# A change to a kernel

A Trainium2 kernel in raw Bass for eight cores. Each change is traced through the code before it is run; then its result is given, and at the end why.

## The inputs

From the reference program:

~~~python
kernel_name = 'mk_metaformer_d1_conv_nchw384_898b98'
~~~

The reference program's inputs, by name, type and shape, before any split over the cores:

~~~text
x: float32 [4, 384, 64, 64]
L0_conv_ln_w: float32 [96]
L0_conv_ln_b: float32 [96]
L0_conv_w_qkv: float32 [128, 96]
L0_conv_bn1_g: float32 [128]
L0_conv_bn1_b: float32 [128]
L0_conv_bn1_m: float32 [128]
L0_conv_bn1_v: float32 [128]
L0_conv_w_proj: float32 [384, 384]
L0_conv_bn2_g: float32 [384]
L0_conv_bn2_b: float32 [384]
L0_conv_bn2_m: float32 [384]
L0_conv_bn2_v: float32 [384]
L0_ffn_c_fc_1: float32 [1536, 32]
L0_ffn_c_fc_2: float32 [1, 12]
L0_ffn_c_proj_1: float32 [32, 1536]
L0_ffn_c_proj_2: float32 [12, 1]
~~~

## The kernel

This version passes the check below. Parts that the changes do not touch are left out, as marked.

~~~python
from contextlib import ExitStack
from itertools import chain
import numpy as np
import concourse.bass as bass
from concourse import mybir
F32, F16, BF16 = mybir.dt.float32, mybir.dt.float16, mybir.dt.bfloat16
ALU = mybir.AluOpType
ACT = mybir.ActivationFunctionType
AX = mybir.AxisListType
ds = bass.ds
B, C, H, W = 4, 384, 64, 64
N = H * W
# ... lines 13 to 15 left out
P = 128
PD, QK = 96, 16
QKV = 2 * QK + PD
KT = C // P
CH = 512
NCH = N // CH
NG = OWN // CH
TPC = CH // P
SKIP = C - PD
NT = N // P
DFF, DR, DB = 1536, 32, 12
JT = DFF // P
# ... lines 28 to 31 left out
KPU = 2
NU = NT // KPU
# ... lines 34 to 41 left out
SCALE = QK ** -0.5
EXP_SHIFT = 10 / SCALE
FULL = (6, 12, 14)
POOL_LOW = tuple(i for i in range(NU) if i not in FULL)
NMX = TPC * NCH
HALF = NU // 2
SEGS = 2 * NG
# ... lines 49 to 60 left out
FINISH_STEPS = 4
SKIP_RELU_AT, SKIP_HIGH_AT = ((8, 9, 11, 12), (1, 4, 7, 10)), (13, 12)
LOW_SKIP_AT = 13
SHIFT_RESIDUAL_AT = {(3, 1): 0, (3, 5): 1, (3, 11): 2}
# ... lines 65 to 94 stand in the diff
    return 6 + s % 2
SHIFT_COL = 400
def unit_no(g, i):
    return g * NU + i - HALF
def unit_at(n):
    return divmod(n + HALF, NU)
UNITS = NG * NU - HALF
def low_no(gq, i):
    return sum(unit_no(g, j) >= 0 and (g, j) <= (gq, i) for g in range(gq + 1) for j in POOL_LOW)
def slot_before(gq, i):
    g, j = (gq, i - RING) if i >= RING else (gq - 1, i - RING + NU)
    return (g, j) if g >= 0 and unit_no(g, j) >= 0 else None
def max_tiles_at(n):
    s, u = 1 + n // HALF, n % HALF
    tiles = []
    for seg in (s + 1, s + 2):
        if 2 <= seg < SEGS:
# ... lines 112 to 116 left out
            first = sum(quotas[:at]) + (MAX_AHEAD if seg == 2 else 0)
            tiles += [(seg, idx) for idx in range(first, first + quotas[at])]
    return tiles
assert sorted(tile for n in range(UNITS) for tile in max_tiles_at(n)) == [
    (seg, idx) for seg in range(2, SEGS) for idx in range(MAX_AHEAD if seg == 2 else 0, SEG_MAX)]
def max_tile_of(seg, idx):
    t, c = divmod(idx, EARLY_CHUNKS)
# ... lines 124 to 126 left out
assert all(kt // TPC < EARLY_CHUNKS or kt // TPC >= NCH - 2 for i in FULL for kt in (KPU * i, KPU * i + 1))
def build(nc, A):
    ctx = ExitStack()
    with ctx:
        def sb(name, shape, dt=F32):
            return ctx.enter_context(nc.sbuf_tensor(name, shape, dt))
        def sem(name):
            return ctx.enter_context(nc.semaphore(name))
# ... lines 135 to 142 left out
        wp_hi = sb("wp_hi", [P, KT, C], F16)
        wp_lo = sb("wp_lo", [P, KT, C], F16)
        wp_raw = sb("wp_raw", [P, KT, C])
        fc_raw = sb("fc_raw", [P, DFF])
        fc1 = sb("fc1", [3 * DR, DFF], F16)
        p1t = sb("p1t", [P, JT, DR])
        p2_row = sb("p2_row", [P, C])
        sum_parts = sb("sum_parts", [P, DR])
        fold = sb("fold", [P, C])
        gelu_scale = sb("gelu_scale", [P, 1])
        binv_row = sb("binv_row", [P, C])
        p2_parts = binv_row
        shift_row = sb("shift_row", [P, C])
        tops = sb("tops", [P, 4])
        top = sb("top", [P, 8])
        col_scale = sb("col_scale", [P, KT])
# ... lines 159 to 163 left out
        xm_hi = sb("xm_hi", [P, NG * TPC, C], F16)
        xm_lo = sb("xm_lo", [P, NG * TPC, C], F16)
        xtok = sb("xtok", [P, NCH, TPC, C])
        wide = sb("wide", [P, N])
        xch = wide[0:PD, :]
# ... lines 169 to 175 stand in the diff
        p_lo = pool32[:, 6144:8192].bitcast(F16).rearrange("p (r n) -> p r n", r=RING)
        gel = pool32[:, 0:JT * CH].rearrange("p (j n) -> p j n", j=JT)
        spread = pool32[:, JT * CH:JT * CH + TPC * C].rearrange("p (t c) -> p t c", t=TPC)
        early_p = pool32[:, 6144:8192].rearrange("p (r n) -> p r n", r=EARLY_RING)
# ... lines 180 to 203 left out
        ur = sb("ur", [P, TPC, DR])
        uf = sb("uf", [P, 2, TPC, DR])
        us = sb("us", [P, 2, TPC, 3 * DR], F16)
        uc = sb("uc", [3 * DR, 2, CH], F16)
        ztok = sb("ztok", [P, 2, TPC, DR])
# ... lines 209 to 211 left out
        bn2 = sb("bn2", [P, 2, KT])
# ... lines 213 to 216 left out
        raw_f = wp_lo[:, :, :].rearrange("p k c -> p (k c)").bitcast(F32)[:, 0:C]
        diag_bn = wp_hi[:, :, :].rearrange("p k c -> p (k c)").bitcast(F32)[:, 0:C].rearrange("p (k n) -> p k n", k=KT)
        bn_mean = xm_hi[:, (NG - 1) * TPC:NG * TPC, :].rearrange("p t c -> p (t c)").bitcast(F32)[:, 0:C]
# ... lines 220 to 222 left out
        ps = ctx.enter_context(nc.psum_tensor("ps", [P, 8, 512], F32))
        def bank16(b, dt):
            return ps[:, b, :].bitcast(dt)
        def full_values(kt):
            return vq[:, value_slot(kt // TPC), kt % TPC, 2 * QK:QKV + 1]
        def acc_tile(s, t):
            return ps[:, acc_bank(s), t * (PD + 1):(t + 1) * (PD + 1)]
        def acc_values(s):
            return ps[:, acc_bank(s), 0:TPC * (PD + 1)].rearrange("p (t n) -> p t n", t=TPC)
        def shift_bank(s):
            return SECOND_SHIFT_BANK if s == 1 else acc_bank(s)
        def shift_of(s, n):
            return ps[:, shift_bank(s), SHIFT_COL + n * TPC:SHIFT_COL + (n + 1) * TPC]
# ... lines 236 to 246 left out
        fc_high = sem("fc_high")
        shift_step = sem("shift_step")
        mean_scaled = sem("mean_scaled")
        wp_ready = sem("wp_ready")
        shift_added = [sem(f"shift_added{q}") for q in range(NG)]
        p2_ready = sem("p2_ready")
# ... lines 253 to 291 left out
        half_kept = sem("half_kept")
        halves_joined = sem("halves_joined")
        rows_ready = sem("rows_ready")
        rows_copied = sem("rows_copied")
# ... lines 296 to 300 left out
        xt_ready = sem("xt_ready")
        xt_copied = sem("xt_copied")
        y_ready = sem("y_ready")
        x1_ready = sem("x1_ready")
# ... lines 305 to 310 left out
        u_split = sem("u_split")
        ut_ready = sem("ut_ready")
        ut_copied = sem("ut_copied")
        h_ready = sem("h_ready")
        g_ready = sem("g_ready")
        z_ready = sem("z_ready")
        z_copied = sem("z_copied")
        down_done = sem("down_done")
        zt_ready = sem("zt_ready")
        zt_copied = sem("zt_copied")
        result_ready = sem("result_ready")
        spread_pool = sem("spread_pool")
        out_dve = sem("out_dve")
        out_pool = sem("out_pool")
        stored = sem("stored")
        xtok_v = A["xtok"].rearrange("(t p) c -> p t c", p=P)
# ... lines 327 to 329 left out
        def _(sp):
            sp.dma_start(raw_qkv[:, :], A["w_qkv"]).then_inc(qkv_loaded, 16)
            sp.dma_start(ln[:, :], A["ln"].partition_broadcast(P)).then_inc(qkv_loaded, 16)
            for t in range(TPC):
                sp.dma_start(xtok[:, 0, t, :], xtok_v[:, t, :]).then_inc(first_arrived[t], 16)
            for j in range(NCH):
                sp.dma_start(xch[:, ds(j * CH, CH)], A["x"][:, ds(j * CH, CH)]).then_inc(x_arrived[j], 16)
                if j >= 1:
                    sp.dma_start(xtok[:, j, :, :], xtok_v[:, j * TPC:(j + 1) * TPC, :]).then_inc(x_arrived[j], 16)
# ... lines 339 to 344 left out
            loads = [
                (bn_mean, A["bn2_m"].partition_broadcast(P)), (shift_row[:, :], A["bn2_b"].partition_broadcast(P)),
                (sum_parts[:, :], A["sum_parts"]), (p2_row[:, :], A["p2_row"].partition_broadcast(P)),
                (fold[:, :], A["c2_row"].partition_broadcast(P)),
                (fc_raw[0:DR, :], A["fc1_t"]), (fc_raw[DR:2 * DR, :], A["fc1_t"]), (fc_raw[2 * DR:3 * DR, :], A["fc1_t"]),
                (p1t[:, 0:JT // 2, :], A["proj1_t"][0:DFF // 2].rearrange("(j p) a -> p j a", p=P)),
                (p1t[:, JT // 2:, :], A["proj1_t"][DFF // 2:].rearrange("(j p) a -> p j a", p=P)),
            ]
            assert (len(scale_loads), len(scale_loads) + len(loads)) == (N_SCALE_LOADS, N_LOADS)
            with nc.allow_non_contiguous_dma(reason="small vectors, once"):
                for dst, src in scale_loads:
# ... lines 356 to 362 stand in the diff
                    sp.wait_ge(out_dve, (q + 1 - RESULTS_POOL) * TPC)
                sp.dma_start(out_v[:, q * TPC:(q + 1) * TPC, :], xtok[:, q, :, :]).then_inc(stored, 16)
            for t in range(TPC):
                sp.wait_ge(out_dve, (NG - 1 - RESULTS_POOL) * TPC + t + 1)
                sp.dma_start(out_v[:, (NG - 1) * TPC + t, :], xtok[:, NG - 1, t, :]).then_inc(stored, 16)
            sp.wait_ge(stored, 16 * (NG - 1 + TPC))
        @block.tensor
        def _(pe):
            mm = pe.matmul
            def set_up_qkv():
                pe.wait_ge(w1_ready, 1)
                pe.transpose(ps[0:PD, SET_UP_BANK, 0:P], w1, ident[:, :])
                mm(ps[0:PD, SET_UP_BANK, P:P + 1], ident[:, 2 * QK:], sc[:, 3:4], start=True, stop=True)
                mm(ps[:, ROW_BANK, 0:P], ones[:, :], diag[:, :], start=True, stop=True).then_inc(set_pe, 1)
            def set_up_scales():
                pe.wait_ge(tau_ready, 1)
                pe.wait_ge(qkv_scaled, NCH - 1)
                for k in range(KT):
                    mm(ps[:, SCALE_BANK, k * P:(k + 1) * P], ones[:, :], diag_bn[:, k, :], start=True, stop=True)
                pe.transpose(ps[0:4, SCALE_BANK, SCALE_COL:SCALE_COL + P], tops[:, :], ident[:, :]).then_inc(set_pe, 1)
            def set_up_tops():
                pe.wait_ge(tops_ready, 1)
                pe.wait_ge(half_kept, 1)
                pe.wait_ge(rows_copied, 3)
                mm(ps[:, TOPS_BANK, 0:4], ones[0:4, :], diag_top, start=True, stop=True).then_inc(set_pe, 1)
            def qkv_products(j):
# ... lines 389 to 391 left out
                for t in range(TPC):
                    last = mm(ps[:, j % 2, t * QKV:(t + 1) * QKV], xch[:, j * CH + t * P:j * CH + (t + 1) * P], w_qkv[:, :],
                              start=True, stop=True)
                last.then_inc(qkv_ready, 1)
            def turn_stacks(j):
# ... lines 397 to 403 left out
                bk = bank16(2, BF16)
                for t in range(TPC):
                    last = pe.transpose(bk[0:NROW, t * P:(t + 1) * P], stk[:, j % 2, t, 0:NROW], ident_b[:, :])
                    if j < NG:
                        last = pe.transpose(bk[0:NSTK, CH + t * P:CH + (t + 1) * P], stk[:, j % 2, t, P:P + NSTK],
                                            ident_b[:, :])
                last.then_inc(stk_turned, 1)
            def max_tile(seg, idx):
# ... lines 412 to 414 left out
                mm(ps[:, MAX_BANKS[n % 2], :], qs[0:NSTK, ds(seg // 2 * CH + t * P, P)], ks[0:NSTK, c * CH:(c + 1) * CH],
                   start=True, stop=True).then_inc(mx_ready, 1)
            def first_max_tile(c, t):
# ... lines 418 to 421 left out
                mm(ps[:, MAX_BANKS[n % 2], :], qs[0:NSTK, t * P:(t + 1) * P], ks[0:NSTK, ds(c * CH, CH)],
                   start=True, stop=True).then_inc(mx_ready, 1)
            def max_rows(seg):
# ... lines 425 to 427 left out
                elif seg >= 2:
                    pe.wait_ge(half_kept, seg // 2)
# ... lines 430 to 432 left out
            def early_scores(kt):
                pe.wait_ge(rows_copied, 1)
                if kt >= 2:
                    pe.wait_ge(early_exp, kt - 1)
                mm(ps[:, EARLY_BANKS[kt % 2], :], ks[0:NROW, kt * P:(kt + 1) * P], qb[0:NROW, :],
                   start=True, stop=True).then_inc(early_scored, 1)
            def early_values(kt):
# ... lines 440 to 442 left out
                for t in range(TPC):
                    last = mm(acc_tile(0, t), early_p[:, kt % EARLY_RING, t * P:(t + 1) * P], full_values(kt),
                              start=(kt == 0 and t == 0), stop=(kt == EARLY_TILES - 1), skip_group_check=True)
                last.then_inc(early_summed, 1)
            def scores(n):
                g, i = unit_at(n)
                pe.wait_ge(rows_copied, 2 + n // HALF)
# ... lines 450 to 453 left out
                elif n == 1:
                    pe.wait_ge(early_exp, EARLY_TILES)
                for h in range(KPU):
                    kt = KPU * i + h
                    last = mm(ps[:, 2 * (i % 2) + h, :], ks[0:NROW, kt * P:(kt + 1) * P], qs[0:NROW, ds(g * CH, CH)],
                              start=True, stop=True)
                last.then_inc(st_ready, 1)
            def values(n, between):
# ... lines 462 to 467 left out
                if n % HALF == 0:
                    if s == 1:
                        pe.wait_ge(early_exp, EARLY_TILES)
                    elif s % 2 == 0:
                        pe.wait_ge(half_kept, g)
# ... lines 473 to 478 stand in the diff
                    kt = KPU * i + h
                    for t in range(TPC):
                        acc = acc_tile(s, t)
                        at = h * CH + t * P
                        first, final = n % HALF == 0 and h == 0 and t == 0, n % HALF == HALF - 1 and h == KPU - 1
                        if i in FULL:
                            last = mm(acc, p32[:, i % RING, at:at + P], full_values(kt),
                                      start=first, stop=final, skip_group_check=True)
                        else:
                            mm(acc, p_hi[:, i % RING, at:at + P], vs[:, kt, 0:PD + 1],
                               start=first, stop=False, skip_group_check=True)
                            mm(acc[:, 0:PD], p_hi[:, i % RING, at:at + P], vs[:, kt, VLO:VP],
                               start=False, stop=False, skip_group_check=True)
                            last = mm(acc, p_lo[:, i % RING, at:at + P], vs[:, kt, 0:PD + 1],
                                      start=False, stop=final, skip_group_check=True)
                last.then_inc(pv_done, 1)
            def unit(n, products):
                g, i = unit_at(n)
                s, u = 1 + n // HALF, n % HALF
                tiles = max_tiles_at(n)
                def next_max():
                    if tiles:
# ... lines 501 to 516 stand in the diff
                    for _ in range(EARLY_PRODUCTS):
                        next(products, None)
                if u == ROWS_AT and s + 1 < SEGS:
                    max_rows(s + 1)
            def turn_input(q, k, bank):
                if k == 0:
                    pe.wait_ge(post, (q + 1) * FINISH_STEPS)
# ... lines 524 to 534 stand in the diff
                    for t in range(TPC):
                        last = pe.transpose(bk[:, part * CH + t * P:part * CH + (t + 1) * P],
                                            src[:, q * TPC + t, k * P:(k + 1) * P], ident_h[:, :])
                last.then_inc(xt_ready, 1)
# ... lines 539 to 553 stand in the diff
                            last.then_inc(y_ready, 1)
# ... lines 555 to 608 stand in the diff
                    if q < NG:
                        up(q, j)
                    if n in LAST_TURN_AT:
                        turn_input(NG - 1, LAST_TURN_AT.index(n), TURN_BANK)
# ... lines 613 to 623 stand in the diff
            def phase_a():
                set_up_qkv()
                pe.wait_ge(w_qkv_ready, 1)
                qkv_products(0)
# ... lines 628 to 669 left out
                max_tile(2, 1)
                early_values(15)
                scores(1)
                max_tile(2, 2)
                max_tile(2, 3)
                scores(2)
            def phase_b():
                products = project(0)
                for n in range(UNITS):
                    unit(n, products)
            phase_a()
            phase_b()
            phase_c()
        @block.scalar
        def _(act):
            qkv_loads = [(bn1[:, :], A["bn1"]), (ident[:, :], A["ident"])]
            assert len(qkv_loads) + 2 == N_QKV_LOADS
# ... lines 687 to 693 stand in the diff
                act.activation(bias_qkv[:, :], ps[:, ROW_BANK, 0:P], ACT.Copy).then_inc(bias_ready, 1)
            def scale_qkv(j):
                s = value_slot(j)
                act.wait_ge(qkv_ready, j + 1)
# ... lines 698 to 703 left out
                for t in range(TPC):
                    last = act.activation(vq[:, s, t, 0:QKV], ps[:, j % 2, t * QKV:(t + 1) * QKV], ACT.Copy,
                                          scale=rstd[:, j, 1, t:t + 1])
                last.then_inc(qkv_scaled, 1)
                act.wait_ge(qkv_scaled, j + 1)
                act.activation(vs[:, ds(j * TPC, TPC), 0:PD], vq[:, s, :, 2 * QK:QKV], ACT.Copy).then_inc(v_hi, 1)
            def skip_tile(q, t):
# ... lines 711 to 714 left out
                last = act.activation(skip[:, t, :], xtok[:, q, t, PD:C], ACT.Relu,
                                      bias=skip_b[:, q, t:t + 1], scale=skip_s[:, q, t:t + 1])
                if t == TPC - 1:
                    last.then_inc(skip_f, 1)
            def skip_high(q):
# ... lines 720 to 722 left out
                act.activation(xm_hi[:, ds(q * TPC, TPC), PD:C], skip[:, :, :], ACT.Copy).then_inc(skip_hi, 1)
            def early_exponentials(kt):
# ... lines 725 to 727 left out
                act.activation(early_p[:, kt % EARLY_RING, :], ps[:, EARLY_BANKS[kt % 2], :], ACT.Exp,
                               scale=SCALE).then_inc(early_exp, 1)
            def stack_k(j):
# ... lines 731 to 734 left out
                for lo, n in ((0, 3), (3, 2), (5, 1)):
                    last = act.activation(stk[:, s, :, lo * QK:(lo + n) * QK].rearrange("p t (l c) -> p t l c", l=n),
                                          parts[:, s, :, 0:n, QK:2 * QK], ACT.Copy)
                last.then_inc(k_stacked, 1)
            def stack_q(j):
                s = j % 2
                for part, (lo, n) in enumerate(((0, 3), (3, 2), (5, 1))):
                    last = act.activation(stk[:, s, :, P + lo * QK:P + (lo + n) * QK].rearrange("p t (l c) -> p t l c", l=n),
                                          parts[:, s, :, part:part + 1, 0:QK].to_broadcast([P, TPC, n, QK]), ACT.Copy)
                last.then_inc(q_stacked, 1)
            def copy_stacks(j):
                act.wait_ge(stk_turned, j + 1)
                src = bank16(2, BF16)
                last = act.activation(ks[0:NROW, ds(j * CH, CH)], src[0:NROW, 0:CH], ACT.Copy)
                if j < NG:
                    last = act.activation(qs[0:NSTK, ds(j * CH, CH)], src[0:NSTK, CH:2 * CH], ACT.Copy)
                last.then_inc(stk_copied, 1)
                if j == 0:
                    act.wait_ge(stk_copied, 1)
                    act.activation(qb[0:NSTK, :], qs[0:NSTK, 0:CH], ACT.Copy)
            def exponentials(gq, i):
                n = unit_no(gq, i)
                scores = ps[:, 2 * (i % 2):2 * (i % 2) + 2, :]
                before = slot_before(gq, i)
# ... lines 759 to 761 left out
                if i in POOL_LOW:
                    act.activation(p_hi[:, i % RING, :].rearrange("p (h n) -> p h n", h=KPU), scores, ACT.Exp,
                                   scale=SCALE).then_inc(high_act, 1)
                if before and before[1] in POOL_LOW:
                    act.wait_ge(low_pool, low_no(*before))
                act.activation(p32[:, i % RING, :].rearrange("p (h n) -> p h n", h=KPU), scores, ACT.Exp,
                               scale=SCALE).then_inc(exp_done, 1)
            def half_factor(g):
                act.wait_ge(factor_ready, g + 1)
                if g >= 1:
                    act.wait_ge(half_kept, g)
                act.activation(factor[:, :], factor_log[:, :], ACT.Exp, scale=SCALE).then_inc(factor_done, 1)
            def unit(n):
# ... lines 775 to 778 left out
                if i in SKIP_RELU_AT[g > 0]:
                    skip_tile(g, SKIP_RELU_AT[g > 0].index(i))
                if i == SKIP_HIGH_AT[g > 0]:
                    skip_high(g)
                if (g, i) == WP_HIGH_AT:
                    act.wait_ge(wp_scaled, 1)
                    act.activation(wp_hi[:, :, :], wp_raw[:, :, :], ACT.Copy, scale=top[:, 5:6]).then_inc(wp_high, 1)
                if (g, i) == FC_HIGH_AT:
                    act.activation(fc1[:, :], fc_raw[0:3 * DR, :], ACT.Copy, scale=top[0:3 * DR, 7:8]).then_inc(fc_high, 1)
                if (g, i) == FOLD_SCALE_AT:
# ... lines 789 to 821 stand in the diff
            scale_qkv(0)
            for j in range(EARLY_CHUNKS):
                stack_k(j)
                stack_q(j)
# ... lines 826 to 853 left out
            for n in range(UNITS):
                unit(n)
            act.activation(table[:, :], ones[:, 0:1], ACT.Gelu)
            phase_c()
        @block.vector
        def _(v):
# ... lines 860 to 864 left out
            def set_up_identities():
                link(v.tensor_copy(ident_h[:, :], ident[:, :]))
                link(v.tensor_copy(ident_b[:, :], ident[:, :]))
                v.sem_inc(identities_ready, 1)
# ... lines 869 to 874 left out
            def center_qkv():
                v.wait_ge(qkv_loaded, 16 * N_QKV_LOADS)
                link(v.tensor_scalar(bvar[:, 0:1], bn1[:, 3:4], BN_EPS, None, ALU.add))
                v.sem_inc(bn_var_ready, 1)
# ... lines 879 to 886 left out
            def set_up_qkv():
# ... lines 888 to 898 left out
                v.sem_inc(w1_ready, 1)
            def copy_column():
                v.wait_ge(w_qkv_ready, 1)
                link(v.tensor_copy(col_scale[0:PD, 0:1], ps[0:PD, SET_UP_BANK, P:P + 1]))
# ... lines 903 to 905 left out
            def set_up_scales():
# ... lines 907 to 917 left out
                v.sem_inc(tau_ready, 1)
            def set_up_tops():
# ... lines 920 to 923 left out
                v.sem_inc(tops_ready, 1)
            def set_up_bounds():
# ... lines 926 to 933 left out
                v.sem_inc(set_up, 1)
            def late_set_up(at):
# ... lines 936 to 946 left out
                if at == WP_LOW_AT:
                    v.wait_ge(wp_high, 1)
                    v.scalar_tensor_tensor(wp_lo[:, :, :], wp_raw[:, :, :], top[:, 5:6], wp_hi[:, :, :],
                                           ALU.mult, ALU.subtract).then_inc(wp_ready, 1)
                if at == FC_LOW_AT:
                    v.wait_ge(fc_high, 1)
                    v.scalar_tensor_tensor(fc1[DR:2 * DR, :], fc_raw[DR:2 * DR, :], top[DR:2 * DR, 7:8], fc1[DR:2 * DR, :],
                                           ALU.mult, ALU.subtract).then_inc(wp_ready, 1)
                if at == FOLD_AT:
# ... lines 956 to 958 left out
                    v.sem_inc(fold_top, 1)
                    v.tensor_tensor(gelu_scale[:, :], top[:, 6:7], sc[:, 8:9], ALU.mult).then_inc(wp_ready, 1)
                    v.tensor_tensor(p2_parts[:, :].rearrange("p (a b) -> p a b", b=DB),
                                    p2_row[:, :].rearrange("p (a b) -> p a b", b=DB),
                                    sum_parts[:, :].unsqueeze(2).to_broadcast([P, DR, DB]), ALU.mult).then_inc(p2_ready, 1)
# ... lines 964 to 975 left out
            def moments(j):
                s = j % 2
                v.wait_ge(a_stat, j * 2 + 1)
                v.sem_inc(passed, 1)
# ... lines 980 to 992 left out
            def max_tile(seg, idx):
# ... lines 994 to 996 left out
                v.tensor_reduce(mxp[:, t, c:c + 1], ps[:, MAX_BANKS[n % 2], :], AX.X, ALU.max).then_inc(mx_free, 1)
            def first_max_tile(c, t):
                n = c * TPC + t
                v.wait_ge(mx_ready, n + 1)
                v.tensor_reduce(mxp[:, t, c:c + 1], ps[:, MAX_BANKS[n % 2], :], AX.X, ALU.max).then_inc(mx_free, 1)
# ... lines 1002 to 1021 left out
            def max_rows(seg):
# ... lines 1023 to 1025 left out
                v.tensor_copy(to, bank16(shift_bank(seg), BF16)[0:3, 0:CH]).then_inc(rows_copied, 1)
            def keep_half(g):
# ... lines 1028 to 1033 left out
                v.tensor_tensor(half_sum, acc_values(2 * g), factor[:, :].unsqueeze(2).to_broadcast([P, TPC, PD + 1]),
                                ALU.mult).then_inc(half_kept, 1)
            def join_halves(g):
                v.wait_ge(half_kept, g + 1)
                v.wait_ge(pv_done, unit_no(g + 1, 0))
                v.tensor_tensor(acc_values(2 * g + 1), acc_values(2 * g + 1), half_sum, ALU.add).then_inc(halves_joined, 1)
            def finish_group(g, step):
                at = ds(g * TPC, TPC)
                s = 2 * g + 1
                if step == 0:
# ... lines 1044 to 1053 left out
                if step == 1:
                    v.wait_ge(post, g * FINISH_STEPS + 2)
                    v.tensor_scalar(xm_hi[:, at, 0:PD], acc_values(s)[:, :, 0:PD], 0.0, None, ALU.max).then_inc(post, 1)
                if step == 2:
                    v.wait_ge(post, g * FINISH_STEPS + 3)
                    v.scalar_tensor_tensor(xm_lo[:, at, 0:PD], acc_values(s)[:, :, 0:PD], 0.0, xm_hi[:, at, 0:PD],
                                           ALU.max, ALU.subtract).then_inc(post, 1)
# ... lines 1061 to 1068 stand in the diff
                    keep_half(g)
                if s % 2 == 0 and u in FINISH_AT:
                    finish_group(g - 1, FINISH_AT.index(u))
                if s + 1 < SEGS:
                    if u == ROWS_AT - 1:
                        max_parts(s + 1)
# ... lines 1075 to 1095 stand in the diff
                v.wait_ge(x1_ready, q * TPC + t + 1)
                v.bn_stats(cst[:, q % 2, t, :], xtok[:, q, t, :]).then_inc(c_stat, 1)
                if t >= 1:
                    fold_tile(q, t - 1)
            def tile_moments(q, t):
                v.wait_ge(c_stat, q * TPC + t + 1)
                v.sem_inc(passed, 1)
                v.bn_aggr(cmv[:, q % 2, t, :], cst[:, q % 2, t, :]).then_inc(c_moments, 1)
            def fold_tile(q, t):
# ... lines 1105 to 1107 left out
                v.scalar_tensor_tensor(cent[:, t, :], xtok[:, q, t, :], cmv[:, q % 2, t, 0:1], fold[:, :],
# ... lines 1109 to 1112 left out
            def normalise(q):
                tile_moments(q, TPC - 1)
                v.wait_ge(c_moments, (q + 1) * TPC)
                v.tensor_scalar(cvar[:, q % 2, :], cmv[:, q % 2, :, 1], LN_FFN_EPS, None, ALU.add).then_inc(c_var, 1)
                fold_tile(q, TPC - 1)
            def split_u(q):
                s = q % 2
                v.wait_ge(c_rstd, q + 1)
                v.wait_ge(folded, (q + 1) * TPC)
                v.tensor_tensor(uf[:, s, :, :], ur[:, :, :],
                                crstd[:, s, :].unsqueeze(2).to_broadcast([P, TPC, DR]), ALU.mult).then_inc(u_split, 1)
                v.wait_ge(u_split, q * 4 + 1)
                v.tensor_copy(us[:, s, :, 0:DR], uf[:, s, :, :]).then_inc(u_split, 1)
                v.tensor_copy(us[:, s, :, DR:2 * DR], uf[:, s, :, :]).then_inc(u_split, 1)
                v.wait_ge(u_split, q * 4 + 2)
                v.tensor_tensor(us[:, s, :, 2 * DR:3 * DR], uf[:, s, :, :], us[:, s, :, 0:DR],
                                ALU.subtract).then_inc(u_split, 1)
            def copy_u(q):
                v.wait_ge(ut_ready, q + 1)
                v.tensor_copy(uc[:, q % 2, :], bank16(u_bank(q), F16)[0:3 * DR, 0:CH]).then_inc(ut_copied, 1)
            def copy_zt(q):
                v.wait_ge(zt_ready, q + 1)
                v.tensor_copy(ztok[:, q % 2, :, :].rearrange("p t a -> p (t a)"),
                              ps[:, TURN_BANK, Z_AT:Z_AT + TPC * DR]).then_inc(zt_copied, 1)
# ... lines 1137 to 1157 stand in the diff
            def stats(j):
                sums(j)
                moments(j)
                input_variance(j)
# ... lines 1162 to 1165 left out
            def phase_b():
# ... lines 1167 to 1170 left out
                for n in range(UNITS):
# ... lines 1172 to 1203 left out
        def _(g):
# ... lines 1205 to 1246 left out
            def low_skip(j):
                tiles = ds(j * TPC, TPC)
                g.wait_ge(skip_hi, j + 1)
                g.tensor_tensor(xm_lo[:, tiles, PD:C], skip[:, :, :], xm_hi[:, tiles, PD:C],
                                ALU.subtract).then_inc(skip_lo, 1)
            def shift_residual(q):
                g.wait_ge(shift_step, 1)
                g.wait_ge(skip_f, q + 1)
                g.dma_start(xtok[:, q, :, :], shift_row[:, :].unsqueeze(1).to_broadcast([P, TPC, C]),
                            accum_op=ALU.add).then_inc(shift_added[q], 16)
            def results(q):
                g.wait_ge(zt_copied, q + 1)
                if q >= 1:
                    g.wait_ge(out_pool, q * TPC)
                for t in range(TPC):
                    g.tensor_tensor(spread[:, t, :].rearrange("p (a b) -> p a b", b=DB), p2_row[:, :].rearrange("p (a b) -> p a b", b=DB),
                                    ztok[:, q, t, :].unsqueeze(2).to_broadcast([P, DR, DB]), ALU.mult).then_inc(spread_pool, 1)
                for t in range(TPC):
                    g.wait_ge(spread_pool, q * TPC + t + 1)
                    g.tensor_tensor(xtok[:, q, t, :], spread[:, t, :], xtok[:, q, t, :], ALU.add).then_inc(out_pool, 1)
            def rstd_c(q, s):
                g.wait_ge(c_var, q + 1)
                g.tensor_tensor(crstd[:, s, :], cvar[:, s, :], expo[:, 0:TPC], ALU.pow).then_inc(c_rstd, 1)
            def low_part(n):
                gq, i = unit_at(n)
                if n == 0:
                    g.wait_ge(early_summed, EARLY_TILES)
                g.wait_ge(high_act, low_no(gq, i))
# ... lines 1275 to 1299 left out
            split_qk(7)
            low_v(6)
            low_v(7)
            for n in range(UNITS):
# ... lines 1304 to 1320 stand in the diff
            "L0_conv_bn2_v": "bn2_v", "L0_ffn_c_fc_1": "c_fc_1", "L0_ffn_c_fc_2": "c_fc_2",
            "L0_ffn_c_proj_1": "c_proj_1", "L0_ffn_c_proj_2": "c_proj_2"}
def shape_constants():
    return {"ident": np.eye(P, dtype=np.float32), "sum_parts": np.tile(np.eye(DR, dtype=np.float32), (P // DR, 1))}
def kernel(**inputs):
# ... lines 1326 to 1328 left out
    shared["w_proj_t"] = np.ascontiguousarray(shared.pop("w_proj").T)
    shared["fc1_t"] = np.ascontiguousarray(shared["c_fc_1"].T)
    shared["proj1_t"] = np.ascontiguousarray(shared.pop("c_proj_1").T)
    shared["c2_row"] = np.concatenate([shared.pop("c_fc_2").reshape(DB)] * DR)
    shared["p2_row"] = np.concatenate([shared.pop("c_proj_2").reshape(DB)] * DR)
    shared["bn1"] = np.ascontiguousarray(np.stack([shared.pop(f"bn1_{v}") for v in "gbmv"], axis=1))
    shared["ln"] = np.concatenate([shared.pop("ln_w"), shared.pop("ln_b")])
    shared.update(shape_constants())
    x = np.asarray(inputs["x"]).reshape(B, C, N)
    in_maps = []
    for core in range(CORES):
        image, half = divmod(core, SHARES)
# ... lines 1341 to 1346 left out
    aps["out"] = nc.dram_tensor("out_0", (OWN, C), F32, kind="ExternalOutput").ap()
    build(nc, aps)
    r = run_bass_kernel_spmd(nc, in_maps, core_ids=list(range(CORES)))
    out = np.empty((B, C, N), np.float32)
    for core in range(CORES):
        image, half = divmod(core, SHARES)
        out[image, :, half * OWN:(half + 1) * OWN] = r.results[core]["out_0"].T
    return out.reshape(B, C, H, W)
~~~

## The check

Each version is built for the chip and then run in the instruction-level simulator with its race detector on. The run must end, and the outputs must be finite and agree with the reference within bounds. A version can fail by a data race, a semaphore race, a deadlock, NaN or inf, wrong values, a read of memory that it has not written, or a refusal by the build. The simulator fills memory that was never written with NaN and refuses most reads of bytes that still belong to an earlier tile. The race detector takes semaphore waits and drains, with what follows from them, as order. Queue order serves between TensorE's matmuls and transposes, except in the row-tile case below; on another engine it does not order a compute instruction's write after an earlier compute instruction's read, whatever the distance. It also counts as data races, when nothing orders them, two engines on one PSUM bank and 32-partition quadrant, reads included; two matmuls from different row tiles of one tiling mode into one bank and quadrant; and two Pool instructions in which different Q7 cores both read or both write the same 16 partitions, the cores being counted from each operand's start partition. A wait on an engine's compute instruction covers its earlier compute instructions. Most reads of SBUF or PSUM bytes last written under another tensor's name are refused, padding included.

## Change 1, to the kernel above

~~~diff
--- before.py
+++ after.py
@@ -65,30 +65,35 @@
 N_QKV_LOADS, N_SCALE_LOADS, N_LOADS = 4, 4, 14
 TOPS_ROW_AT, BOUNDS_AT = (0, 13), (0, 14)
 TERMS = 3 * KT
-PRODUCTS_AHEAD = (6, 6, 6, 0)
-PRODUCTS_AT = [5] * 6 + [2] * 2 + [5, 5, 4, 3] + [2] * 6 + [3] * 6 + [3] * 3
-assert sum(PRODUCTS_AHEAD) + sum(PRODUCTS_AT) == (NG - 1) * TPC * TERMS
-DOWN_AFTER, Z_COPY_AFTER, Z_TURN_AFTER, LAST_TURN_AT = 6, 15, 19, (8, 10, 11)
-EARLY_TURNS = {4: (0, 0, 5), 5: (0, 1, 4), 6: (0, 2, 5), 11: (1, 0, 6), 12: (1, 1, 6), 13: (1, 2, 6)}
-EARLY_PRODUCTS, PRODUCTS_FROM = 6, 7
-EARLY_OUT = (9, 10, 12, 13)
-NORMALISE_AT, SPLIT_AT = 14, 15
+PAIRS = JT // 2
+PRODUCTS_AHEAD = (6, 6, 0, 0)
+PRODUCTS_AT = [5] * PAIRS + [5] * PAIRS
+assert sum(PRODUCTS_AHEAD) + sum(PRODUCTS_AT) == 2 * TPC * TERMS
+DOWN_AFTER, Z_COPY_AFTER, Z_TURN_AT, LAST_TURN_AT = 3, 8, 14, (2, 3, 4)
+EARLY_TURNS = {4: ((0, 0, 5),), 5: ((0, 1, 4), (1, 0, 7)), 6: ((0, 2, 5), (1, 1, 7)), 7: ((1, 2, 7),)}
+TURN_NO = {(0, 0): 0, (0, 1): 1, (1, 0): 2, (0, 2): 3, (1, 1): 4, (1, 2): 5}
+TURN_AFTER = {(0, 2): (0, 0), (1, 1): (1, 0), (1, 2): (1, 1)}
+THIRD_TURN_AT = NU - 2
+EARLY_PRODUCTS, PRODUCTS_FROM = 8, 7
+EARLY_OUT = {9: (0, 0), 10: (0, 1), 11: (0, 2), 12: (0, 3), 13: (1, 0), 14: (1, 1), 15: (1, 2)}
+NORMALISE_AT, SPLIT_AT = 12, 14
 WP_SCALED_AT, WP_HIGH_AT, WP_LOW_AT, SHIFT_AT = (1, 10), (1, 13), (2, 10), (2, 13)
 FC_HIGH_AT, FC_LOW_AT, FOLD_AT, FOLD_SCALE_AT = (2, 14), (3, 4), (3, 5), (3, 7)
-UP_BANKS = (0, 1, 2)
-Z_BANK = 3
-TILE_BANKS = (4, 5, 6)
+TURN_BANKS = (0, 1, 2)
+UP_BANKS = (0, 2)
+Z_BANK = 6
+TILE_BANKS = (4, 5)
 TURN_BANK = 7
 Z_AT = CH // 2
-RESULTS_POOL = 2
+RESULTS_POOL = 1
 MAX_BANKS = (4, 5)
 ROW_BANK, SET_UP_BANK = 3, 7
 SCALE_BANK, TOPS_BANK, SCALE_COL = 0, 6, C
 SECOND_SHIFT_BANK = 1
-def tile_bank(q, t):
-    return TILE_BANKS[t % 2] if q == 0 else TILE_BANKS[((q - 1) * TPC + t) % len(TILE_BANKS)]
-def result_bank(q, t):
-    return TILE_BANKS[((NG - 1 + q - RESULTS_POOL) * TPC + t) % len(TILE_BANKS)]
+def tile_bank(t):
+    return TILE_BANKS[t % len(TILE_BANKS)]
+def turn_no(q, k):
+    return TURN_NO[q, k] if q < 2 else q * KT + k
 def u_bank(q):
     return Z_BANK if q == 0 else TURN_BANK
 def acc_bank(s):
@@ -169,7 +174,7 @@
         cent = wide[:, 0:TPC * C].rearrange("p (t c) -> p t c", t=TPC)
         xc = [half_kb.bitcast(F16).rearrange("p (k a n) -> p k a n", k=KT, a=2)
               for half_kb in (wide[:, TPC * C:2 * TPC * C], fc_raw[:, :])]
-        zs = wide[:, 3072:3584]
+        zs = [wide[:, 3072:3584], wide[:, 3584:4096]]
         pool32 = sb("pool32", [P, 8192])
         p32 = pool32[:, 0:RING * UW].rearrange("p (r n) -> p r n", r=RING)
         p_hi = pool32[:, 4096:6144].bitcast(F16).rearrange("p (r n) -> p r n", r=RING)
@@ -356,7 +361,7 @@
                     sp.dma_start(dst, src).then_inc(scales_loaded, 16)
                 for dst, src in loads:
                     sp.dma_start(dst, src).then_inc(w_loaded, 16)
-            for q in range(NG - 1):
+            for q in (1, 0, 2):
                 if q < RESULTS_POOL:
                     sp.wait_ge(out_pool, (q + 1) * TPC)
                 else:
@@ -473,6 +478,8 @@
                         pe.wait_ge(set_up, 1)
                     else:
                         pe.wait_ge(post, g * FINISH_STEPS)
+                        if g == NG - 1:
+                            pe.wait_ge(xt_copied, len(TURN_NO))
                 for h in range(KPU):
                     if h == 1:
                         between()
@@ -501,16 +508,17 @@
                         max_tile(*tiles.pop(0))
                 if (g, i) == TOPS_ROW_AT:
                     set_up_tops()
-                if g == NG - 1 and i in EARLY_TURNS:
-                    turn_input(*EARLY_TURNS[i])
+                if g == NG - 1:
+                    for turn in EARLY_TURNS.get(i, ()):
+                        turn_input(*turn)
                 next_max()
                 if n + LEAD < UNITS:
                     scores(n + LEAD)
                 next_max()
-                if n == UNITS - 1:
+                if (g, i) == (NG - 1, THIRD_TURN_AT):
                     pe.wait_ge(exp_done, UNITS)
                     for k in range(KT):
-                        turn_input(2, k, UP_BANKS[k])
+                        turn_input(2, k, TURN_BANKS[k])
                 values(n, next_max)
                 next_max()
                 if g == NG - 1 and i >= PRODUCTS_FROM:
@@ -524,11 +532,11 @@
                     pe.wait_ge(skip_lo, q + 1)
                 if q == 0 and k == 0:
                     pe.wait_ge(mx_free, SEGS * SEG_MAX)
-                if q == 0 and k == 2:
-                    pe.wait_ge(xt_copied, 1)
-                if q == 1 and k == 0:
-                    pe.wait_ge(half_kept, NG)
-                if q == 1 or q == NG - 1:
+                if (q, k) == (1, 0):
+                    pe.wait_ge(rows_copied, SEGS)
+                if (q, k) in TURN_AFTER:
+                    pe.wait_ge(xt_copied, TURN_NO[TURN_AFTER[q, k]] + 1)
+                if q == NG - 1:
                     pe.wait_ge(xt_copied, q * KT + k)
                 bk = bank16(bank, F16)
                 for part, src in ((0, xm_hi), (1, xm_lo)):
@@ -539,15 +547,13 @@
             def project(q):
                 terms = [(part, k, w) for k in range(KT) for part, w in ((0, wp_hi), (0, wp_lo), (1, wp_hi))]
                 for t in range(TPC):
-                    bk = ps[:, tile_bank(q, t), 0:C]
+                    bk = ps[:, tile_bank(t), 0:C]
                     for n, (part, k, w) in enumerate(terms):
                         if n == 0:
-                            pe.wait_ge(xt_copied, (q + 1) * KT)
+                            pe.wait_ge(xt_copied, turn_no(q, KT - 1) + 1)
                             if q == 0:
                                 pe.wait_ge(wp_ready, 1)
-                            if q == 0 and t >= 2 or q == 1 and t < 2:
-                                pe.wait_ge(x1_ready, q * TPC + t - 1)
-                            elif (q, t) > (1, 2):
+                            if (q, t) > (0, 1):
                                 pe.wait_ge(x1_ready, q * TPC + t + 1 - len(TILE_BANKS))
                         last = mm(bk, xc[q % 2][:, k, part, t * P:(t + 1) * P], w[:, k, :], start=(n == 0), stop=(n == TERMS - 1))
                         if n == TERMS - 1:
@@ -555,54 +561,64 @@
                         yield
             def turn_u(q):
                 pe.wait_ge(u_split, (q + 1) * 4)
+                if q == 0:
+                    pe.wait_ge(half_kept, NG)
                 if q >= 1:
                     pe.wait_ge(xt_copied, NG * KT)
+                if q == NG - 1:
+                    pe.wait_ge(zt_copied, 1)
                 for t in range(TPC):
                     last = pe.transpose(bank16(u_bank(q), F16)[0:3 * DR, t * P:(t + 1) * P], us[:, q % 2, t, :], ident_h[:, :])
                 last.then_inc(ut_ready, 1)
             def up(q, j):
-                n = q * JT + j
+                n = q * PAIRS + j
                 if j == 0:
                     pe.wait_ge(ut_copied, q + 1)
                     pe.wait_ge(wp_ready, 2)
-                if n < len(UP_BANKS):
-                    pe.wait_ge(xt_copied, 2 * KT + n + 1)
-                pe.wait_ge(g_ready, n + 1)
-                mm(ps[:, UP_BANKS[n % len(UP_BANKS)], :], fc1[:, j * P:(j + 1) * P], uc[:, q % 2, :], start=True, stop=True
-                   ).then_inc(h_ready, 1)
+                if n == 0:
+                    pe.wait_ge(xt_copied, 2 * KT + 2)
+                elif n == 1:
+                    pe.wait_ge(xt_copied, 3 * KT)
+                else:
+                    pe.wait_ge(g_ready, n - 1)
+                for h in range(2):
+                    last = mm(ps[:, UP_BANKS[n % 2] + h, :], fc1[:, (2 * j + h) * P:(2 * j + h + 1) * P], uc[:, q % 2, :],
+                              start=True, stop=True)
+                last.then_inc(h_ready, 1)
             def down(q, r):
-                pe.wait_ge(g_ready, q * JT + 4 * r + 4 + len(UP_BANKS))
+                pe.wait_ge(g_ready, q * PAIRS + 2 * r + 2)
                 if r == 0 and q >= 1:
                     pe.wait_ge(z_copied, q)
                 for c in range(4):
                     last = mm(ps[c * DR:(c + 1) * DR, Z_BANK, :], p1t[:, 4 * r + c, :], gel[:, 4 * r + c, :],
                               start=(r == 0), stop=(r == JT // 4 - 1), tile_position=(0, c * DR))
                 last.then_inc(down_done, 1)
+            def result(q, t):
+                n = (q - RESULTS_POOL) * TPC + t
+                pe.wait_ge(z_copied, q + 1)
+                if n == 0:
+                    pe.wait_ge(p2_ready, 1)
+                if n < len(TILE_BANKS):
+                    pe.wait_ge(x1_ready, NG * TPC + n + 1 - len(TILE_BANKS))
+                else:
+                    pe.wait_ge(out_dve, n + 1 - len(TILE_BANKS))
+                mm(ps[:, tile_bank(t), 0:C], zs[q % 2][:, t * P:(t + 1) * P], p2_parts[:, :], start=True, stop=True
+                   ).then_inc(result_ready, 1)
             def turn_z(q):
                 pe.wait_ge(z_copied, q + 1)
-                if q >= RESULTS_POOL:
-                    if q == RESULTS_POOL:
-                        pe.wait_ge(p2_ready, 1)
-                    for t in range(TPC):
-                        n = NG * TPC + (q - RESULTS_POOL) * TPC + t
-                        if n - len(TILE_BANKS) < NG * TPC:
-                            pe.wait_ge(x1_ready, n + 1 - len(TILE_BANKS))
-                        else:
-                            pe.wait_ge(out_dve, n + 1 - len(TILE_BANKS) - NG * TPC)
-                        last = mm(ps[:, result_bank(q, t), 0:C], zs[:, t * P:(t + 1) * P], p2_parts[:, :], start=True, stop=True)
-                        last.then_inc(result_ready, 1)
-                    return
-                if q >= 1:
-                    pe.wait_ge(zt_copied, q)
-                for t in range(TPC):
-                    last = mm(ps[:, TURN_BANK, Z_AT + t * DR:Z_AT + (t + 1) * DR], zs[:, t * P:(t + 1) * P], sum_parts[:, :],
-                              start=True, stop=True)
+                for t in range(TPC):
+                    last = mm(ps[:, TURN_BANK, Z_AT + t * DR:Z_AT + (t + 1) * DR], zs[q % 2][:, t * P:(t + 1) * P],
+                              sum_parts[:, :], start=True, stop=True)
                 last.then_inc(zt_ready, 1)
             def phase_c():
-                products = chain(*(project(q) for q in range(1, NG)))
-                for n in range(NG * JT + Z_TURN_AFTER - JT + 1):
-                    q, j = divmod(n, JT)
+                products = chain(project(2), project(3))
+                results = [(q, t) for q in range(RESULTS_POOL, NG - 1) for t in range(TPC)]
+                for n in range(NG * PAIRS + DOWN_AFTER - 1):
+                    q, j = divmod(n, PAIRS)
                     if j == 0 and q < NG:
+                        if q == NG - 1:
+                            result(*results.pop(0))
+                            result(*results.pop(0))
                         turn_u(q)
                         for _ in range(PRODUCTS_AHEAD[q]):
                             next(products)
@@ -613,11 +629,16 @@
                     if n < len(PRODUCTS_AT):
                         for _ in range(PRODUCTS_AT[n]):
                             next(products)
-                    done, step = divmod(n - DOWN_AFTER, 4)
+                    done, step = divmod(n - DOWN_AFTER, 2)
                     if step == 0 and 0 <= done < NG * JT // 4:
                         down(*divmod(done, JT // 4))
-                    if n >= Z_TURN_AFTER and (n - Z_TURN_AFTER) % JT == 0:
-                        turn_z((n - Z_TURN_AFTER) // JT)
+                    if n == Z_TURN_AT:
+                        turn_z(0)
+                    if n >= (NG - 1) * PAIRS and results:
+                        result(*results.pop(0))
+                assert not results
+                for t in range(TPC):
+                    result(NG - 1, t)
             def first_maxima(c, first, count):
                 for t in range(first, first + count):
                     first_max_tile(c, t)
@@ -687,7 +708,6 @@
             with nc.allow_non_contiguous_dma(reason="small vectors, once"):
                 for dst, src in qkv_loads:
                     act.dma_start(dst, src).then_inc(qkv_loaded, 16)
-            act.sem_inc(g_ready, len(UP_BANKS))
             def copy_weights():
                 act.wait_ge(set_pe, 1)
                 act.activation(w_qkv[:, :], ps[0:PD, SET_UP_BANK, 0:P], ACT.Copy).then_inc(w_qkv_ready, 1)
@@ -789,33 +809,34 @@
                     act.wait_ge(fold_top, 1)
                     act.activation(fold[:, :], fold[:, :], ACT.Copy, scale=sc[:, 9:10]).then_inc(fold_scaled, 1)
             def gelu(q, j):
-                n = q * JT + j
+                n = q * PAIRS + j
                 act.wait_ge(h_ready, n + 1)
-                if q >= 1 and j % 4 == 0:
-                    act.wait_ge(down_done, (q - 1) * (JT // 4) + j // 4 + 1)
-                act.activation(gel[:, j, :], ps[:, UP_BANKS[n % len(UP_BANKS)], :], ACT.Gelu, scale=gelu_scale[:, 0:1]).then_inc(g_ready, 1)
+                if q >= 1 and j % 2 == 0:
+                    act.wait_ge(down_done, (q - 1) * (JT // 4) + j // 2 + 1)
+                act.activation(gel[:, 2 * j:2 * j + 2, :], ps[:, UP_BANKS[n % 2]:UP_BANKS[n % 2] + 2, :], ACT.Gelu,
+                               scale=gelu_scale[:, 0:1]).then_inc(g_ready, 1)
             def copy_z(q):
                 act.wait_ge(down_done, (q + 1) * (JT // 4))
-                if 1 <= q <= RESULTS_POOL:
-                    act.wait_ge(zt_ready, q)
-                if q > RESULTS_POOL:
-                    act.wait_ge(result_ready, (q - RESULTS_POOL) * TPC)
-                act.activation(zs[:, :], ps[:, Z_BANK, :], ACT.Copy).then_inc(z_copied, 1)
+                if q == 2:
+                    act.wait_ge(zt_ready, 1)
+                if q == 3:
+                    act.wait_ge(result_ready, TPC)
+                act.activation(zs[q % 2], ps[:, Z_BANK, :], ACT.Copy).then_inc(z_copied, 1)
             def copy_turned(q, k, bank):
                 act.wait_ge(xt_ready, q * KT + k + 1)
                 act.activation(xc[q % 2][:, k, :, :].rearrange("p a n -> p (a n)"), bank16(bank, F16),
                                ACT.Copy).then_inc(xt_copied, 1)
             def phase_c():
                 for k in range(KT):
-                    copy_turned(2, k, UP_BANKS[k])
-                for n in range(NG * JT + Z_COPY_AFTER - JT + 1):
-                    q, j = divmod(n, JT)
+                    copy_turned(2, k, TURN_BANKS[k])
+                for n in range(NG * PAIRS + Z_COPY_AFTER - PAIRS + 1):
+                    q, j = divmod(n, PAIRS)
                     if q < NG:
                         gelu(q, j)
                     if n in LAST_TURN_AT:
                         copy_turned(NG - 1, LAST_TURN_AT.index(n), TURN_BANK)
-                    if n >= Z_COPY_AFTER and (n - Z_COPY_AFTER) % JT == 0:
-                        copy_z((n - Z_COPY_AFTER) // JT)
+                    if n >= Z_COPY_AFTER and (n - Z_COPY_AFTER) % PAIRS == 0:
+                        copy_z((n - Z_COPY_AFTER) // PAIRS)
             act.wait_ge(set_dve, 1)
             act.activation(table[:, :], ones[:, 0:1], ACT.Exp)
             copy_weights()
@@ -1061,8 +1082,9 @@
             def unit(n):
                 g, i = unit_at(n)
                 s, u = 1 + n // HALF, n % HALF
-                if g == NG - 1 and i in EARLY_TURNS:
-                    copy_turned(*EARLY_TURNS[i])
+                if g == NG - 1:
+                    for turn in EARLY_TURNS.get(i, ()):
+                        copy_turned(*turn)
                 for tile in max_tiles_at(n):
                     max_tile(*tile)
                 if s % 2 == 1 and u == KEEP_AT:
@@ -1075,21 +1097,21 @@
                     if u == ROWS_AT:
                         max_rows(s + 1)
                 late_set_up((g, i))
+                if g == NG - 1 and i == SPLIT_AT:
+                    split_u(0)
                 if g == NG - 1 and i in EARLY_OUT:
-                    residual(0, EARLY_OUT.index(i))
+                    residual(*EARLY_OUT[i])
                 if g == NG - 1 and i == NORMALISE_AT:
                     normalise(0)
-                if g == NG - 1 and i == SPLIT_AT:
-                    split_u(0)
             def copy_turned(q, k, bank):
-                v.wait_ge(xt_ready, q * KT + k + 1)
+                v.wait_ge(xt_ready, turn_no(q, k) + 1)
                 v.tensor_copy(xc[q % 2][:, k, :, :].rearrange("p a n -> p (a n)"),
                               bank16(bank, F16)).then_inc(xt_copied, 1)
             def residual(q, t):
                 if t == 0:
                     v.wait_ge(shift_added[q], 16)
                 v.wait_ge(y_ready, q * TPC + t + 1)
-                v.scalar_tensor_tensor(xtok[:, q, t, :], ps[:, tile_bank(q, t), 0:C], top[:, 4:5],
+                v.scalar_tensor_tensor(xtok[:, q, t, :], ps[:, tile_bank(t), 0:C], top[:, 4:5],
                                        xtok[:, q, t, :], ALU.mult, ALU.add).then_inc(x1_ready, 1)
                 if t >= 1:
                     tile_moments(q, t - 1)
@@ -1137,21 +1159,24 @@
             def results(q):
                 for t in range(TPC):
                     v.wait_ge(result_ready, (q - RESULTS_POOL) * TPC + t + 1)
-                    v.tensor_tensor(xtok[:, q, t, :], ps[:, result_bank(q, t), 0:C], xtok[:, q, t, :],
+                    v.tensor_tensor(xtok[:, q, t, :], ps[:, tile_bank(t), 0:C], xtok[:, q, t, :],
                                     ALU.add).then_inc(out_dve, 1)
             def phase_c():
                 copy_u(0)
                 for step in range(len(FINISH_AT)):
                     finish_group(NG - 1, step)
-                for q in range(1, NG):
-                    for t in range(TPC):
-                        residual(q, t)
-                        if t == 0 and q >= 2:
-                            copy_u(q - 1)
+                residual(1, 3)
+                normalise(1)
+                for q in range(2, NG):
+                    residual(q, 0)
+                    split_u(q - 1)
+                    residual(q, 1)
+                    copy_u(q - 1)
+                    residual(q, 2)
+                    residual(q, 3)
                     normalise(q)
-                    if q >= 2:
-                        copy_zt(q - 2)
-                    split_u(q)
+                copy_zt(0)
+                split_u(NG - 1)
                 copy_u(NG - 1)
                 for q in range(RESULTS_POOL, NG):
                     results(q)
@@ -1304,17 +1329,18 @@
                 gq, i = unit_at(n)
                 if i in POOL_LOW:
                     low_part(n)
+                if (gq, i) == (NG - 1, NORMALISE_AT + 1):
+                    rstd_c(0, 0)
                 if i == LOW_SKIP_AT:
                     low_skip(gq)
                 if (gq, i) in SHIFT_RESIDUAL_AT:
                     shift_residual(SHIFT_RESIDUAL_AT[gq, i])
             shift_residual(NG - 1)
-            rstd_c(0, 0)
             rstd_c(1, 1)
             rstd_c(2, 0)
+            rstd_c(3, 1)
+            g.wait_ge(u_split, NG * 4)
             results(0)
-            rstd_c(3, 1)
-            results(1)
 _WEIGHTS = {"L0_conv_ln_w": "ln_w", "L0_conv_ln_b": "ln_b", "L0_conv_w_qkv": "w_qkv",
             "L0_conv_bn1_g": "bn1_g", "L0_conv_bn1_b": "bn1_b", "L0_conv_bn1_m": "bn1_m", "L0_conv_bn1_v": "bn1_v",
             "L0_conv_w_proj": "w_proj", "L0_conv_bn2_g": "bn2_g", "L0_conv_bn2_b": "bn2_b", "L0_conv_bn2_m": "bn2_m",
~~~

### Trace

**1. Hunks.**
- Constants: PAIRS = 12//2 = 6, new product schedules, TURN_NO, EARLY_TURNS, EARLY_PRODUCTS 8, EARLY_OUT reaching group 1, UP_BANKS (0, 2), TILE_BANKS (4, 5), Z_BANK 6, RESULTS_POOL 1, `tile_bank(t)`, `turn_no`.
- `zs` becomes two views of `wide`.
- SP: stores in the order 1, 0, 2.
- PE: `values` gains an `xt_copied` wait; `unit` takes several turns and moves the third turn to unit (3,14); `turn_input` has new waits; `project`, `turn_u`, `up`, `down`, `result`, `turn_z` and `phase_c` are rewritten.
- ACT: the initial `g_ready` credit is dropped; paired gelu, `copy_z`, `phase_c`.
- DVE: early turns, the order in `unit`, `copy_turned`, `residual`, `results`, `phase_c`.
- Pool: `rstd_c(0, 0)` moves into the units, and the tail is reordered.

**2. Sizes.** SHARES is 2 (eight cores, four images), so NG = 4, NU = 16, HALF = 8, UNITS = 56, KT = 3, TERMS = 9. Unit (3,0) is n = 40 with s = 6; (3,8) is n = 48 with s = 7. The assertion holds: 12 + 60 = 72 = 2·4·9.

**3. Turn order.** PE issues (0,0) at i = 4; (0,1), (1,0) at 5; (0,2), (1,1) at 6; (1,2) at 7. TURN_NO gives 0 to 5 in that order, so `v.wait_ge(xt_ready, turn_no(q, k) + 1)` expects 1 to 6 correctly. On bank 5, (0,2) waits `xt_copied` 1; on bank 7, (1,1) waits 3 and (1,2) waits 5. These counts agree.

**4. Bank 7 during segment 6.** Segments 5 and 7 accumulate in bank 7. Turn (1,0) waits `rows_copied` 8, which comes from `max_rows(7)` on DVE. PE issues its own `max_rows(7)` at the end of the unit u == ROWS_AT, so ROWS_AT must be at most 4 or PE blocks itself at i = 5. ROWS_AT and FINISH_AT are left out, so nothing is charged here. `values` at n = 48 waits `xt_copied` 6, so the last copy out of bank 7 is ordered before segment 7 accumulates there.

**5. Bytes of `xc[1]`.** It is `fc_raw[:, :]` viewed as F16: 3·2·512 halves = 1536 words, all of `fc_raw`. The k = 0 copy covers words 0 to 511 on all 128 partitions. Does any reader of `fc_raw` precede it without a wait? ACT reads it at (2,14), and DVE takes `v.wait_ge(fc_high, 1)` at (3,4), so that reader is ordered. The other reader is DVE itself at FC_LOW_AT = (3,4): `v.scalar_tensor_tensor(fc1[DR:2 * DR, :], fc_raw[DR:2 * DR, :], ...).then_inc(wp_ready, 1)`, on partitions 32 to 63.

The write formerly came at (3,11), where PE had taken `pe.wait_ge(half_kept, NG)`. That was a later DVE instruction, so it covered the read. The change removes that wait and moves the write to the top of DVE unit (3,5).

**6. Is that write still ordered?** In DVE unit (3,4) the order is `copy_turned(0, 0)`, max tiles, finishing, `max_rows`, then `late_set_up`. The FC_LOW read is therefore the unit's last DVE work. At (3,5), `copy_turned(0, 1)` waits `xt_ready` 2 and `copy_turned(1, 0)` waits `xt_ready` 3.

The PE turn behind `xt_ready` 3 has waited `post` 8, `skip_lo` 2 and `rows_copied` 8, and earlier `mx_free` for all maxima. The `rows_copied` 8 increment must come from unit 4 or earlier by step 4, and within unit 4 `max_rows` still precedes `late_set_up`. The only increment at or after the read is `wp_ready`, which PE first waits on in `project(0)` at i = 7. DVE has no wait of its own on `wp_ready` in the printed `copy_turned`.

So the read of `fc_raw[32:64]` and the write of `xc[1][:, 0]` share bytes with no semaphore path between them. The stated check does not let DVE queue order serve for a write after an earlier read. The Trainium skill's VectorE page also says that the pipeline drain is a start-to-start gap rather than a visibility fence; it speaks there of a read after a write, so the finding rests on the check's own rule.

**7. Who runs `project(1)`?** `phase_b` is not in the diff and still reads `products = project(0)`: 36 products. Units 7 to 15 take 8 each, 72 in all, and `next(products, None)` hides the exhaustion. `phase_c` now starts at `chain(project(2), project(3))`. No caller of `project(1)` remains.

**8. Consequence.** `y_ready` stops at 4 during the units. DVE at (3,12) does `residual(0, 3)` and `normalise(0)`. At (3,13) EARLY_OUT gives `residual(1, 0)`, which waits `y_ready` 1·4 + 0 + 1 = 5. Could `project(2)` supply the fifth? PE enters `phase_c` through `turn_u(0)`, which waits `u_split` 4. `split_u(0)` sits at DVE unit (3,14), behind the stuck residual. PE and DVE wait on each other for ever: a second certain fault, later in time than step 6.

**9. Third turn.** At (3,14) PE waits `exp_done` 56. If LEAD is at least 1, the scores of n = 55 are already issued; LEAD is left out. Banks 0, 1 and 2 are then free of exponentials.

**10. Up and gelu.** Pair 0 uses banks 0, 1 and waits `xt_copied` 8; pair 1 uses 2, 3 and waits 9; pair n waits `g_ready` n − 1, meaning pair n − 2 is read. That is consistent without the old credit. `down(q, r)` consumes four slices and waits 2r + 2 pairs, which matches.

**11. Z copies.** `zs[q % 2]` for q = 2 waits `zt_ready` 1, for q = 3 `result_ready` 4, the last use of each half. `turn_u(3)` waits `zt_copied` 1 before bank 7 is reused. These close.

**12. Weighing.** Two faults stand. The unordered overwrite of `fc_raw` occurs at unit (3,5) on every schedule, since the order is fixed by one queue and no wait covers it. The missing `project(1)` stops the run at unit (3,13). A detector running with the simulator should meet the overwrite first; were it not to count that pair, the forecast would be the hang. The forecast is a data race on `fc_raw`/`xc[1]`, with deadlock as the close second.

Verdict before the run: it fails with a data race (chance of passing: 2 in 100).

### Result

The version failed with a data race.

~~~text
RaceCondition: Single-core race (core 0)
WRITE(fc_raw) without proper synchronization with prior op READ(fc_raw) which is DVE instruction #410, but this WRITE is only synchronized with DVE instructions through #409.
Prior Instruction I-3897 : DVE TensorScalarPtr wait:S[fc_high]>=1 out=[dt.float16@fc1_set+49152:[[1536, 32], [1, 1536]]] in=[dt.float32@fc_raw_set+49152:[[1536, 32], [1, 1536]], dt.float32@top_set+263:[[8, 32], [1, 1]], dt.float16@fc1_set+49152:[[1536, 32], [1, 1536]]] op0=AluOpType.mult reverse0=False op1=AluOpType.subtract reverse1=False apply_transpose=False is_tensor_scalar_addr=False is_scalar_tensor_tensor=True is_tensor_tensor_scan=False negate_second_output=False  update:S[wp_ready]++1
Current Instruction I-3901 : DVE TensorCopy wait:S[xt_ready]>=3 out=[dt.float16@fc_raw_set:[[3072, 128], [1, 1024]]] in=[dt.float16@ps_set+7168:[[8192, 128], [1, 1024]]]  update:S[xt_copied]++1
~~~

## Trying a fix

Step 6 found it: DVE #410 (I-3897) is the FC_LOW_AT read, I-3901 with `xt_ready` >= 3 is `copy_turned(1, 0)`, ordered only through #409. The copy needs `wp_ready` 2. Steps 7 and 8 name the next fault, the missing `project(1)` in `phase_b`, mended too.

~~~diff
--- before.py
+++ after.py
@@ -696,5 +696,5 @@
                 scores(2)
             def phase_b():
-                products = project(0)
+                products = chain(project(0), project(1))
                 for n in range(UNITS):
                     unit(n, products)
@@ -1106,4 +1106,6 @@
             def copy_turned(q, k, bank):
                 v.wait_ge(xt_ready, turn_no(q, k) + 1)
+                if (q, k) == (1, 0):
+                    v.wait_ge(wp_ready, 2)
                 v.tensor_copy(xc[q % 2][:, k, :, :].rearrange("p a n -> p (a n)"),
                               bank16(bank, F16)).then_inc(xt_copied, 1)
~~~

`wp_ready` reaches 2 on the FC_LOW read at (3,4), before the copy at (3,5), so the wait orders it and cannot block. Chaining `project(1)` makes 72 products, eight in each of nine units; tile 4 ends in unit 12, before `residual(1, 0)` at 13, and each `x1_ready` wait is met by a residual whose tile PE finished earlier. The risk is that phase C has never run in this form, and left-out waits in `fold_tile` matter. Chance of passing: 82 in 100.

The patched version passed the check.

The run confirms that `wp_ready` 2 orders the copy and that the whole version ends with right values; it was not run on a chip. The wait cures the race. It holds `copy_turned(1, 0)` until the `FC_LOW_AT` read has completed and keeps the early turn. The copies of turns (1, 1) and (1, 2) into `xc[1]` follow the same wait on DVE. The `project(1)` hunk was not tested alone, so that it was needed rests on the count in steps 7 and 8.

## Why change 1 failed

The check's rule decides: queue order on DVE does not order a write after an earlier read. Previously `pe.wait_ge(half_kept, NG)` stood before this turn and covered the read through a later DVE instruction.

For a chip it is unclear: the queue is strict FIFO, `copy_turned(0, 1)` stands between the read and the write, and the stale results that the Trainium skill's VectorE page measures are same-engine reads after a write, which is the other order.

The trace in hindsight. Steps 5 and 6 decided it. One false claim is in step 6, "The only increment at or after the read is `wp_ready`": `copy_turned(0, 1)` also increments `xt_copied` (to 2) between the read and the write. PE waits for no such count before turn (1, 0), so the finding stands. Step 4 rested on the left-out `ROWS_AT`; the race message agrees with its order.

The hang of steps 7 and 8 recounts correctly: `project(0)` gives 36 products, `y_ready` stops at 4, and `residual(1, 0)` needs 5. It was not run, since the race came first. The patched version does not have it: `chain(project(0), project(1))` supplies all 72.

To carry over. When a copy into an aliased buffer is moved earlier, or a wait before it is removed, find the last compute reader of the old contents on each engine, the copying engine included, and every DMA that reads them, and check that a wait reaching the write covers each such reader's own increment or, for a compute reader, that of a later compute instruction of its engine, or that a drain orders the two. When a generator's consumer starts at a later stage, check that some caller still runs the skipped one.
